# A change to a kernel

A Trainium2 kernel in raw Bass. Each change is traced through the code before it is run; then its result is given, and at the end why.

## The inputs

From the reference program:

~~~python
kernel_name = 'mk_rec_standalone_d1_rec_r8_4ff927'
_drawn_inputs = setup_inputs
def setup_inputs(seed: int=0):
    np.random.seed(seed)
    _w = jnp.asarray
    def _rec_inputs():
        import jax
        import jax.numpy as jnp
        _rk = jax.random.key(seed)
        r_feature_emb = -0.000611745 + 1.00059 * jax.random.normal(jax.random.fold_in(_rk, 1), (512, 39, 64), jnp.float32)
        return r_feature_emb
    r_feature_emb = _rec_inputs()
    def _L0_rec_setup():
        import jax, jax.numpy as jnp
        import numpy as np
        B, F, D = (1024, 39, 64)
        UNITS = [64, 64, 64]
        key = jax.random.key(seed)
        ks = jax.random.split(key, 16)
        inp = {'feature_emb': jax.random.normal(ks[0], (B, F, D), dtype=jnp.float32)}
        for i in range(3):
            inp[f'gw{i + 1}'] = jax.random.normal(ks[1 + i], (D, D), dtype=jnp.float32) * (1.0 / np.sqrt(D))
            inp[f'gb{i + 1}'] = jnp.zeros((D,), dtype=jnp.float32)
        m_prev = F
        for i, u in enumerate(UNITS):
            fan_in = F * m_prev
            inp[f'cw{i + 1}'] = jax.random.normal(ks[5 + i], (u, F, m_prev), dtype=jnp.float32) * (1.0 / np.sqrt(fan_in))
            inp[f'cb{i + 1}'] = jnp.zeros((u,), dtype=jnp.float32)
            m_prev = u
        inp['fcW'] = jax.random.normal(ks[9], (1, sum(UNITS)), dtype=jnp.float32) * (1.0 / np.sqrt(sum(UNITS)))
        inp['fcb'] = jnp.zeros((1,), dtype=jnp.float32)
        return inp
    _L0_rec_all = _L0_rec_setup()
    _L0_rec_in = {k: v for k, v in _L0_rec_all.items() if k in ('gw1', 'gb1', 'gw2', 'gb2', 'gw3', 'gb3', 'cw1', 'cb1', 'cw2', 'cb2', 'cw3', 'cb3', 'fcW', 'fcb')}
    del _L0_rec_all
    return {'r_feature_emb': r_feature_emb, 'L0_rec_gw1': _L0_rec_in['gw1'], 'L0_rec_gb1': _L0_rec_in['gb1'], 'L0_rec_gw2': _L0_rec_in['gw2'], 'L0_rec_gb2': _L0_rec_in['gb2'], 'L0_rec_gw3': _L0_rec_in['gw3'], 'L0_rec_gb3': _L0_rec_in['gb3'], 'L0_rec_cw1': _L0_rec_in['cw1'], 'L0_rec_cb1': _L0_rec_in['cb1'], 'L0_rec_cw2': _L0_rec_in['cw2'], 'L0_rec_cb2': _L0_rec_in['cb2'], 'L0_rec_cw3': _L0_rec_in['cw3'], 'L0_rec_cb3': _L0_rec_in['cb3'], 'L0_rec_fcW': _L0_rec_in['fcW'], 'L0_rec_fcb': _L0_rec_in['fcb']}
def setup_inputs(seed=0):
    import zlib
    import numpy as np
    out = dict(_drawn_inputs(seed))
    spreads = {'L0_rec_gb1': (0.0, 0.1),
     'L0_rec_gb2': (0.0, 0.1),
     'L0_rec_gb3': (0.0, 0.1),
     'L0_rec_cb1': (0.0, 0.1),
     'L0_rec_cb2': (0.0, 0.1),
     'L0_rec_cb3': (0.0, 0.1)}
    factors = {}
    for name, (base, spread) in spreads.items():
        noise = np.random.default_rng([zlib.crc32(name.encode()), seed]).standard_normal(out[name].shape)
        drawn = base * np.exp(spread * noise) if base else spread * noise
        out[name] = jnp.asarray(drawn.astype(out[name].dtype))
    for name, factor in factors.items():
        out[name] = (out[name] * factor).astype(out[name].dtype)
    return out
~~~

## The kernel

This version passes the check below. Lines that stand in the diff are not repeated here, as marked.

~~~python
from contextlib import ExitStack
import numpy as np
import concourse.bass as bass
from concourse import mybir
F32 = mybir.dt.float32
F32R = mybir.dt.float32r
ALU = mybir.AluOpType
ACT = mybir.ActivationFunctionType
AX_X = mybir.AxisListType.X
B, F, D = 512, 39, 64
O = 64
SIDE_B = 8
# ... lines 13 to 58 stand in the diff
        run(Step(n, n), Step(n + 1, n + 1))
    trips = (PAIRS - 1 - first) // BUFS
    with eng.Fori(0, trips) as trip:
        for k in range(BUFS):
            n = first + k
            run(Step(trip * BUFS + n, n, trip), Step(trip * BUFS + n + 1, n + 1, trip))
    for n in range(first + trips * BUFS, last + 1):
        run(Step(n, n), Step(n + 1, n + 1) if n < last else None)
def wait(eng, sem, value):
    if not isinstance(value, int) or value > 0:
        eng.wait_ge(sem, value)
def cin_kernel(nc, x0t, x0h, gw, c1_in, c2_in, cw3, fc3, cols, rows, sel_in, out):
    with ExitStack() as ctx:
        def sb(name, shape, dt=F32):
            return ctx.enter_context(nc.sbuf_tensor(name, shape, dt))
# ... lines 74 to 80 stand in the diff
        w3 = sb("w3", [KH, 2 * O])
        fc3_sb = sb("fc3_sb", [KH, O])
        cols_sb = sb("cols_sb", [128, 7])
        rows_sb = sb("rows_sb", [2, 2 * O + 1])
        sel_raw = sb("sel_raw", [128, J1 * K1 + J2 * K2 + I2 * K2])
        sel = sb("sel", [128, J1 * K1 + J2 * K2 + I2 * K2], F32R)
        hsplit = sb("hsplit", [128, BUFS, 2, 2, N], F32R)
# ... lines 88 to 94 stand in the diff
        x1sum = sb("x1sum", [128, PAIRS * SIDE_B])
        ysum = sb("ysum", [128, PAIRS * SIDE_B])
        x1tot = sb("x1tot", [128, PAIRS * SIDE_B])
        cb1d = sb("cb1d", [128, 1])
        const_row = sb("const_row", [2, O])
# ... lines 100 to 106 stand in the diff
        sel2 = sel[:, J1 * K1:J1 * K1 + J2 * K2].rearrange("k (j p) -> k j p", j=J2)
        sel_x = sel[:, J1 * K1 + J2 * K2:].rearrange("k (i p) -> k i p", i=I2)
        weights_in = sem("weights_in")
        constants_in = sem("constants_in")
        w3_in = sem("w3_in")
        x0t_in = [sem(f"x0t_in{k}") for k in range(BUFS)]
        x0rep_in = [sem(f"x0rep_in{k}") for k in range(BUFS)]
        zeros_done = sem("zeros_done")
        sel_done = sem("sel_done")
        w3_mult = sem("w3_mult")
        w3_done = sem("w3_done")
        h_made = sem("h_made")
        h_head = sem("h_head")
        h_rest = sem("h_rest")
        spread = sem("spread")
        hpool_copied = sem("hpool_copied")
        multiplied = sem("multiplied")
        pool_multiplied = sem("pool_multiplied")
        contracted = sem("contracted")
        x1_head = sem("x1_head")
        x1_rest = sem("x1_rest")
        x1_spread = sem("x1_spread")
        x1_copied = sem("x1_copied")
        g_made = sem("g_made")
        g_copied = sem("g_copied")
        x2_taken = sem("x2_taken")
        sums_done = sem("sums_done")
        prep = sem("prep")
        y_made = sem("y_made")
# ... lines 136 to 162 stand in the diff
            sp.dma_start(rows_sb[:, :], rows[:, :]).then_inc(constants_in, 16)
            cw3_to = x1rep[:, :, :, :].rearrange("p s i n -> p (s i n)")
            sp.dma_start(cw3_to[0:F, :], cw3[:, :]).then_inc(w3_in, 16)
# ... lines 166 to 181 stand in the diff
            sp.wait_ge(y_out, 16)
        @block.tensor
        def _(pe):
            def make_h(q, buf, uses):
                if q == 0:
                    pe.wait_ge(x0t_in[buf], uses * 16)
                bank = misc[q % 2]
                for b in range(QB):
                    for side in range(2):
                        row = side * SIDE_B + q * QB + b
# ... lines 192 to 235 stand in the diff
                        between(i)
            def run(step, following):
                n = step.n
                def spread_two(i):
                    if i == 0:
# ... lines 241 to 253 stand in the diff
                        spread_ahead(t)
                    if t == T_G and step.has2:
# ... lines 256 to 269 stand in the diff
                        make_h(q, m % BUFS, step.trip + m // BUFS + 1)
                    if present and step.static == 0:
                        spread_ahead(t)
                    if t == T_SPREAD and step.has1 and not present:
                        for i in range(I2):
                            spread_two(i)
                    elif present:
                        contract(step, t, spread_two if t == T_SPREAD and step.has1 else None)
            pe.wait_ge(weights_in, 32)
            pe.wait_ge(zeros_done, 4)
            for q in range(QUARTERS):
                if q >= 2:
                    pe.wait_ge(h_rest, q - 1)
                make_h(q, 0, 1)
# ... lines 284 to 291 stand in the diff
            nc.tensor.matmul(misc[1][0:2, 0:PAIRS * SIDE_B], one_sides, ysum[:, :], start=True, stop=False)
            nc.tensor.matmul(misc[1][0:2, 0:PAIRS * SIDE_B], fc1_sides, x1tot[:, :], start=False, stop=True).then_inc(y_made, 1)
        @block.scalar
        def _(act):
            def heads(q, m, buf):
                act.wait_ge(h_made, m * QUARTERS + q + 1)
                cut = slice(q * QB * D, (q + 1) * QB * D)
                for side in range(2):
                    rows_ = slice(side * REST, side * REST + F)
                    src = misc[q % 2][rows_, 0:QB * 3 * D].rearrange("h (b l e) -> h b l e", b=QB, l=3)
                    dst = hsplit[rows_, buf, side, :, cut].rearrange("h l (b e) -> h b l e", b=QB)
                    nc.scalar.copy(dst, src[:, :, 0:2, :])
# ... lines 304 to 329 stand in the diff
                        last.then_inc(x1_head, 1)
                    if t == T_SPREAD and step.has1:
                        if step.static == 0:
                            act.wait_ge(w3_done, 1)
# ... lines 334 to 343 stand in the diff
        def _(dve):
            def rests(q, m, buf):
                dve.wait_ge(h_head, m * QUARTERS + q + 1)
                cut = slice(q * QB * D, (q + 1) * QB * D)
                for side in range(2):
                    here, there = slice(side * REST, side * REST + F), slice((1 - side) * REST, (1 - side) * REST + F)
                    src = misc[q % 2][here, 0:QB * 3 * D].rearrange("h (b l e) -> h b l e", b=QB, l=3)
                    head = hsplit[here, buf, side, :, cut].bitcast(F32).rearrange("h l (b e) -> h b l e", b=QB)
                    rest = hsplit[there, buf, side, :, cut].rearrange("h l (b e) -> h b l e", b=QB)
# ... lines 353 to 377 stand in the diff
                n = step.n
                dve.wait_ge(x1_head, n + 1)
                nc.vector.tensor_reduce(x1sum[:, bass.ds(n * SIDE_B, SIDE_B)], by_row(acc1), AX_X, ALU.add)
                for side in range(2):
                    here, there = slice(side * O, (side + 1) * O), slice((1 - side) * O, (2 - side) * O)
                    last = nc.vector.scalar_tensor_tensor(out=x1split[there, side, :], in0=acc1[here, :], scalar=cb1[here, :],
                                                          in1=x1split[here, side, :].bitcast(F32), op0=ALU.add, op1=ALU.subtract)
                last.then_inc(x1_rest, 1)
            def take_x2(m, end_of_units):
                dve.wait_ge(contracted, end_of_units)
                dve.wait_ge(g_copied, m + 1)
                nc.vector.scalar_tensor_tensor(out=x2g[:, :], in0=acc2[:, :], scalar=cb2, in1=g_sb[:, :],
                                               op0=ALU.add, op1=ALU.mult).then_inc(x2_taken, 1)
                dve.wait_ge(x2_taken, m + 1)
                nc.vector.tensor_reduce(ysum[:, bass.ds(m * SIDE_B, SIDE_B)], by_row(x2g[:, :]), AX_X, ALU.add).then_inc(prep, 1)
            def run(step, following):
                for t in range(UNITS):
                    if t in step.slots:
                        multiply(step, t)
                    if step.static == 0 and t == T_W3:
                        dve.wait_ge(w3_mult, 1)
                        for side in range(2):
                            rows_ = slice(side * REST, side * REST + F)
                            last = nc.vector.tensor_reduce(w3[rows_, side * O:(side + 1) * O], w3_stage()[rows_], AX_X, ALU.add)
# ... lines 402 to 409 stand in the diff
            nc.vector.memset(hsplit[:, :, :, :, :].rearrange("p k s l n -> p (k s l n)").bitcast(F32), 0.0).then_inc(zeros_done, 1)
            nc.vector.memset(h3[:, :, :].rearrange("p k n -> p (k n)"), 0.0).then_inc(zeros_done, 1)
            nc.vector.memset(w3[:, :], 0.0).then_inc(zeros_done, 1)
            dve.wait_ge(weights_in, 32)
            nc.vector.tensor_copy(sel[:, :], sel_raw[:, :]).then_inc(sel_done, 1)
            dve.wait_ge(zeros_done, 4)
            for q in range(QUARTERS):
                rests(q, 0, 0)
            dve.wait_ge(constants_in, 64)
            nc.vector.tensor_tensor(out=const_row[:, :], in0=rows_sb[:, 0:O], in1=rows_sb[:, O:2 * O], op=ALU.mult).then_inc(sel_done, 1)
            dve.wait_ge(sel_done, 2)
            nc.vector.tensor_reduce(const_y[:, 0:1], const_row[:, :], AX_X, ALU.add).then_inc(sel_done, 1)
            dve.wait_ge(sel_done, 3)
            nc.vector.tensor_scalar(const_y[:, 1:2], const_y[:, 0:1], float(D), rows_sb[:, 2 * O:2 * O + 1], ALU.mult, ALU.add).then_inc(sel_done, 1)
# ... lines 424 to 430 stand in the diff
            dve.wait_ge(prep, PAIRS + 1)
            nc.vector.tensor_copy(const_row[:, 0:1], const_y[:, 1:2]).then_inc(sums_done, 1)
            dve.wait_ge(y_made, 1)
            dve.wait_ge(sums_done, 1)
            nc.vector.tensor_scalar(y_sb[:, :], misc[1][0:2, 0:PAIRS * SIDE_B], const_row[:, 0:1], None, ALU.add).then_inc(y_done, 1)
        @block.gpsimd
        def _(pool):
            stage = w3_stage()
            pool.wait_ge(w3_in, 64)
# ... lines 440 to 458 stand in the diff
    from concourse.bass_utils import run_bass_kernel_spmd
    p = {k: np.asarray(v) for k, v in inputs.items()}
# ... lines 461 to 470 stand in the diff
    cw3 = p["L0_rec_cw3"].transpose(1, 2, 0).reshape(F, -1)
    cols = np.zeros((128, 7), np.float32)
    for side in range(2):
        half = slice(side * O, (side + 1) * O)
        cols[half, 0], cols[half, 1], cols[half, 2] = p["L0_rec_cb1"], p["L0_rec_cb2"], fc[0, O:2 * O]
        cols[half, 3 + side], cols[half, 5 + side] = fc[0, :O], 1.0
    rows = np.stack([np.concatenate([fc[0, 2 * O:], p["L0_rec_cb3"], p["L0_rec_fcb"]])] * 2)
# ... lines 478 to 491 stand in the diff
    nc = bacc.Bacc("TRN2", target_bir_lowering=False, num_devices=1)
    args = [nc.dram_tensor(f"{k}_dram", a.shape, mybir.dt.from_np(a.dtype), kind="ExternalInput").ap() for k, a in arrays.items()]
    y = nc.dram_tensor("y_dram", (B, 1), F32, kind="ExternalOutput").ap()
    cin_kernel(nc, *args, y)
    result = run_bass_kernel_spmd(nc, [{f"{k}_dram": a for k, a in arrays.items()}], core_ids=[0])
    return result.results[0]["y_dram"]
~~~

## The check

Each version is built for the chip and then run in the instruction-level simulator with its race detector on. The run must end, and the outputs must be finite and agree with the reference within bounds. A version can fail by a data race, a semaphore race, a deadlock, NaN or inf, wrong values, a read of memory that it has not written, or a refusal by the build. The simulator fills memory that was never written with NaN and refuses most reads of bytes that still belong to an earlier tile.

## Change 1, to the kernel above

~~~diff
--- before.py
+++ after.py
@@ -13,46 +13,56 @@
 N = SIDE_B * D
 PAIRS = B // (2 * SIDE_B)
 U1, V1 = 6, 20
-J1, I1 = -(-F // U1), -(-F // V1)
-V1_STARTS = (0, F - V1)
+J1, I1 = -(-F // V1), -(-F // U1)
+GROUPS = ((0, 4), (4, 3))
+GROUP = 4
 U2, V2 = 8, 16
 J2, I2 = -(-F // U2), O // V2
 K1, K2 = U1 * V1, U2 * V2
 REST = 64
 KH = REST + F
 POOL_TILES = 2
-ORDER = [(1, 0), (1, 1), (2, 0), (1, 2), (1, 3), (2, 1), (1, 4), (1, 5), (2, 2), (1, 6), (2, 3), (2, 4)]
+UNITS1, UNITS2 = len(GROUPS) * J1, J2
+ORDER = [(1, 0), (1, 1), (2, 0), (1, 2), (2, 1), (2, 2), (1, 3), (2, 3), (2, 4)]
 UNITS = len(ORDER)
 T_X2 = 1
-T_W3 = 7
 T_G = 2
-T_H = 4
-T_X1 = 10
-T_SPREAD = 11
+T_H = 3
+T_X1 = 7
+T_SPREAD = 8
+T_W3 = 3
+T_LAST1 = ORDER.index((1, UNITS1 - 1))
 QUARTERS = 4
 QB = SIDE_B // QUARTERS
 SPREADS = 2 * I2
 BUFS = 3
-assert UNITS % BUFS == 0 and UNITS % 2 == 0 and J1 + J2 == UNITS
+assert UNITS % BUFS == 0 and UNITS1 + UNITS2 == UNITS
+def tiles_of(layer, number):
+    if layer == 2:
+        return number, 0, I2
+    group, j = divmod(number, J1)
+    return j, *GROUPS[group]
 class Step:
     def __init__(self, n, static, trip=0):
         self.n, self.static, self.trip = n, static, trip
         self.has1 = static < PAIRS
         self.has2 = static >= 1
         self.has_h = static + 1 < PAIRS
+        self.t_h = T_H if static else 0
         self.slots = [t for t, (layer, _) in enumerate(ORDER) if (layer == 1 and self.has1) or (layer == 2 and self.has2)]
-        self.before = 0 if static == 0 else (n - 1) * UNITS + J1
-        self.before_static = 0 if static == 0 else (static - 1) * UNITS + J1
+        self.before = 0 if static == 0 else (n - 1) * UNITS + UNITS1
+        self.before_static = 0 if static == 0 else (static - 1) * UNITS + UNITS1
     def unit(self, t):
         k = self.slots.index(t)
         return (*ORDER[t], self.before + k, self.before_static + k)
-def ahead(step, following, t):
-    k = step.slots.index(t) + 2
+def side_ahead(step, following, t, sides):
+    units, side = divmod(sides, 2)
+    k = step.slots.index(t) + units
     if k < len(step.slots):
-        return step, step.unit(step.slots[k])
+        return step, step.unit(step.slots[k]), side
     if following is None:
-        return None, None
-    return following, following.unit(following.slots[k - len(step.slots)])
+        return None
+    return following, following.unit(following.slots[k - len(step.slots)]), side
 def steps_of(eng, run, last=PAIRS):
     first = 2
     for n in range(first):
@@ -74,7 +84,7 @@
         def sem(name):
             return ctx.enter_context(nc.semaphore(name))
         x0t_sb = sb("x0t_sb", [D + 1, BUFS, 2 * SIDE_B * F])
-        x0rep = sb("x0rep", [K1, BUFS, I1, 2 * N])
+        x0rep = sb("x0rep", [K1, BUFS, GROUP, 2 * N])
         gw_sb = sb("gw_sb", [D + 1, 3 * D])
         c1 = sb("c1", [K1, J1, I1, O])
         c2 = sb("c2", [K2, J2, I2, O])
@@ -88,7 +98,7 @@
         h3 = sb("h3", [KH, BUFS, N])
         x1split = sb("x1split", [128, 2, N], F32R)
         x1rep = sb("x1rep", [K2, 2, I2, N])
-        hpool = sb("hpool", [K2, 2, N])
+        hpool = sb("hpool", [K2, BUFS, N])
         prod = sb("prod", [128, BUFS, 2, I2, N])
         g_sb = sb("g_sb", [128, N])
         x2g = sb("x2g", [128, N])
@@ -100,7 +110,7 @@
         const_y = sb("const_y", [2, 2])
         y_sb = sb("y_sb", [2, PAIRS * SIDE_B])
         ps = ctx.enter_context(nc.psum_tensor("ps", [128, 8, N], F32))
-        acc1, acc2, misc = ps[:, 4, :], ps[:, 5, :], (ps[:, 6, :], ps[:, 7, :])
+        acc1, acc2, misc, g_bank = ps[:, 3, :], ps[:, 4, :], (ps[:, 5, :], ps[:, 6, :], ps[:, 7, :]), ps[:, 7, :]
         cb1, cb2, fc2 = cols_sb[:, 0:1], cols_sb[:, 1:2], cols_sb[:, 2:3]
         fc1_sides, one_sides = cols_sb[:, 3:5], cols_sb[:, 5:7]
         sel1 = sel[:, 0:J1 * K1].rearrange("k (j p) -> k j p", j=J1)
@@ -136,27 +146,46 @@
         y_done = sem("y_done")
         y_out = sem("y_out")
         def rep_bank(u, side):
-            return ps[:, 2 * (u % 2) + side, :]
+            return ps[:, (2 * u + side) % BUFS, :]
         def w3_stage():
             return x1rep[0:KH, :, :, :].rearrange("p s i n -> p (s i n)").rearrange("p (m o) -> p m o", o=O)
+        def x0_group(eng, step, number, side):
+            group, j = divmod(number, J1)
+            g = len(GROUPS) * step.static + group
+            if j == 0:
+                eng.wait_ge(x0rep_in[g % BUFS], (step.trip * len(GROUPS) + g // BUFS + 1) * (16 * U1))
+            return x0rep[:, g % BUFS, 0:GROUPS[group][1], side * N:(side + 1) * N]
         block = ctx.enter_context(nc.Block())
         @block.sync
         def _(sp):
-            def load_pair(m, buf, free_units):
-                if free_units is not None:
+            def unit_number(n, t):
+                return t if isinstance(n, int) and n == 0 else (n - 1) * UNITS + UNITS1 + t
+            def load_x0t(m, buf, reused):
+                if reused:
                     sp.wait_ge(h_made, (m - BUFS + 1) * QUARTERS)
                 sp.dma_start(x0t_sb[0:D, buf, :], x0t[:, bass.ds(m * (2 * SIDE_B * F), 2 * SIDE_B * F)]).then_inc(x0t_in[buf], 16)
-                if free_units is not None:
-                    sp.wait_ge(multiplied, 2 * free_units)
-                for i, v0 in enumerate(V1_STARTS):
-                    for u in range(U1):
-                        sp.dma_start(x0rep[u * V1:(u + 1) * V1, buf, i, :],
-                                     x0h[v0:v0 + V1, bass.ds(m * (2 * N), 2 * N)]).then_inc(x0rep_in[buf], 16)
-            def layer1_end(n):
-                return J1 if isinstance(n, int) and n == 0 else (n - 1) * UNITS + J1 + ORDER.index((1, J1 - 1)) + 1
+            def load_group(m, group, buf, last_reader):
+                if last_reader is not None:
+                    sp.wait_ge(multiplied, 2 * (last_reader + 1))
+                    sp.wait_ge(pool_multiplied, last_reader + 1)
+                i0, tiles = GROUPS[group]
+                for u in range(U1):
+                    rows_ = x0h.rearrange("(i u) n -> u i n", u=U1)[u, i0:i0 + tiles, bass.ds(m * (2 * N), 2 * N)]
+                    sp.dma_start(x0rep[u * V1:(u + 1) * V1, buf, 0:tiles, :],
+                                 rows_.unsqueeze(0).to_broadcast([V1, tiles, 2 * N])).then_inc(x0rep_in[buf], 16)
+            def load_pair(m, static):
+                load_x0t(m, static % BUFS, static >= BUFS)
+                if static == 2:
+                    before0, before1 = unit_number(0, UNITS1 - 1), unit_number(1, 1)
+                else:
+                    before0, before1 = unit_number(m - 2, T_LAST1), unit_number(m - 1, 1)
+                load_group(m, 0, 2 * static % BUFS, before0)
+                load_group(m, 1, (2 * static + 1) % BUFS, before1)
             sp.dma_start(gw_sb[:, :], gw[:, :]).then_inc(weights_in, 16)
             sp.dma_start(sel_raw[:, :], sel_in[:, :]).then_inc(weights_in, 16)
-            load_pair(0, 0, None)
+            load_x0t(0, 0, False)
+            load_x0t(1, 1, False)
+            load_group(0, 0, 0, None)
             sp.dma_start(c1[:, :, :, :].rearrange("p j i o -> p (j i o)"), c1_in[:, :]).then_inc(constants_in, 16)
             sp.dma_start(cols_sb[:, :], cols[:, :]).then_inc(constants_in, 16)
             sp.dma_start(c2[:, :, :, :].rearrange("p j i o -> p (j i o)"), c2_in[:, :]).then_inc(constants_in, 16)
@@ -166,16 +195,16 @@
             sp.dma_start(cw3_to[F:REST, :], cw3[0:REST - F, :]).then_inc(w3_in, 16)
             sp.dma_start(cw3_to[REST:KH, :], cw3[:, :]).then_inc(w3_in, 16)
             sp.dma_start(fc3_sb[:, :], fc3[:, :].to_broadcast([KH, O])).then_inc(w3_in, 16)
-            load_pair(1, 1, None)
-            load_pair(2, 2, None)
-            load_pair(3, 0, layer1_end(0))
-            trips = (PAIRS - 4) // BUFS
+            load_group(0, 1, 1, None)
+            load_group(1, 0, 2, None)
+            load_group(1, 1, 0, unit_number(0, 1))
+            load_pair(2, 2)
+            trips = (PAIRS - 3) // BUFS
             with sp.Fori(0, trips) as trip:
                 for k in range(BUFS):
-                    m = trip * BUFS + 4 + k
-                    load_pair(m, (4 + k) % BUFS, layer1_end(m - BUFS))
-            for m in range(4 + trips * BUFS, PAIRS):
-                load_pair(m, m % BUFS, layer1_end(m - BUFS))
+                    load_pair(trip * BUFS + 3 + k, 3 + k)
+            for m in range(3 + trips * BUFS, PAIRS):
+                load_pair(m, m)
             sp.wait_ge(y_done, 1)
             sp.dma_start(out.rearrange("(n s b) o -> s n (b o)", s=2, b=SIDE_B),
                          y_sb[:, :].rearrange("s (n b) -> s n b", b=SIDE_B)).then_inc(y_out, 16)
@@ -192,44 +221,45 @@
                         last = nc.tensor.matmul(bank[side * REST:side * REST + F, b * 3 * D:(b + 1) * 3 * D],
                                                 x0t_sb[:, buf, row * F:(row + 1) * F], gw_sb[:, :], start=True, stop=True)
                 last.then_inc(h_made, 1)
-            def spread_h(step, unit):
-                layer, j, u, us = unit
+            def spread_h(step, unit, side):
+                layer, number, u, us = unit
                 pair_static = step.static if layer == 1 else step.static - 1
-                for side in range(2):
-                    wait(pe, multiplied, 2 * (u - 2) + side + 1)
-                    lhs = sel1[0:KH, j, :] if layer == 1 else sel2[0:KH, j, :]
-                    k = K1 if layer == 1 else K2
-                    nc.tensor.matmul(rep_bank(us, side)[0:k, :], lhs, hsplit[0:KH, pair_static % BUFS, side, layer - 1, :],
-                                     start=True, stop=True).then_inc(spread, 1)
-            def spread_x1(k, n):
+                if layer == 1 and number == 0 and side == 0:
+                    pe.wait_ge(h_rest, (step.n + 1) * QUARTERS)
+                wait(pe, multiplied, 2 * u + side - BUFS + 1)
+                j, k = tiles_of(layer, number)[0], (K1, K2)[layer - 1]
+                lhs = (sel1, sel2)[layer - 1][0:KH, j, :]
+                nc.tensor.matmul(rep_bank(us, side)[0:k, :], lhs, hsplit[0:KH, pair_static % BUFS, side, layer - 1, :],
+                                 start=True, stop=True).then_inc(spread, 1)
+            def spread_x1(k):
                 side, i = divmod(k, I2)
-                nc.tensor.matmul(misc[1 - k % 2][:, :], sel_x[:, i, :], x1split[:, side, :], start=True, stop=True).then_inc(x1_spread, 1)
+                nc.tensor.matmul(misc[k % 3][:, :], sel_x[:, i, :], x1split[:, side, :], start=True, stop=True).then_inc(x1_spread, 1)
             def before_spread_x1(k, step):
                 n = step.n
-                if k >= 2:
-                    pe.wait_ge(x1_copied, n * SPREADS + k - 1)
-                elif k == 1 and step.has2:
+                if k >= 3:
+                    pe.wait_ge(x1_copied, n * SPREADS + k - 2)
+                elif k == 2 and step.has2:
                     pe.wait_ge(g_copied, n)
-                elif step.has_h:
-                    pe.wait_ge(h_rest, (n + 1) * QUARTERS + (QUARTERS if k == 0 else QUARTERS - 1))
+                elif k < 2 and step.has_h:
+                    pe.wait_ge(h_rest, (n + 1) * QUARTERS + QUARTERS - 1 + k)
                 else:
-                    wait(pe, x1_copied, n * SPREADS - 1 + k)
+                    wait(pe, x1_copied, n * SPREADS)
             def contract(step, t, between):
-                layer, j, u, us = step.unit(t)
-                acc, c, tiles, k = (acc1, c1, I1, K1) if layer == 1 else (acc2, c2, I2, K2)
-                units = J1 if layer == 1 else J2
-                if j == 0:
+                layer, number, u, us = step.unit(t)
+                j, i0, tiles = tiles_of(layer, number)
+                acc, c, k, units = (acc1, c1, K1, UNITS1) if layer == 1 else (acc2, c2, K2, UNITS2)
+                if number == 0:
                     if layer == 1:
                         wait(pe, x1_rest, step.n)
                     else:
                         wait(pe, x2_taken, step.n - 1)
                 pe.wait_ge(multiplied, 2 * (u + 1))
                 for i in range(tiles):
-                    if layer == 2 and i == (0 if between else I2 - POOL_TILES):
-                        pe.wait_ge(pool_multiplied, (step.n - 1) * J2 + j + 1)
+                    if i == (0 if between else tiles - POOL_TILES):
+                        pe.wait_ge(pool_multiplied, u + 1)
                     for side in range(2):
-                        last = nc.tensor.matmul(acc[side * O:(side + 1) * O, :], c[:, j, i, :], prod[0:k, us % BUFS, side, i, :],
-                                                start=(j == 0 and i == 0), stop=(j == units - 1 and i == tiles - 1))
+                        last = nc.tensor.matmul(acc[side * O:(side + 1) * O, :], c[:, j, i0 + i, :], prod[0:k, us % BUFS, side, i, :],
+                                                start=(number == 0 and i == 0), stop=(number == units - 1 and i == tiles - 1))
                     if i == tiles - 1:
                         last.then_inc(contracted, 1)
                     if between:
@@ -241,13 +271,12 @@
                         pe.wait_ge(x1_rest, n + 1)
                     for k in (2 * i, 2 * i + 1):
                         before_spread_x1(k, step)
-                        spread_x1(k, n)
+                        spread_x1(k)
                 def spread_ahead(t):
-                    other, unit = ahead(step, following, t)
-                    if unit is not None:
-                        if unit[:2] == (1, 0):
-                            pe.wait_ge(h_rest, (other.n + 1) * QUARTERS)
-                        spread_h(other, unit)
+                    for sides in (BUFS, BUFS + 1):
+                        found = side_ahead(step, following, t, sides)
+                        if found:
+                            spread_h(*found)
                 for t in range(UNITS):
                     present = t in step.slots
                     if present and step.static > 0:
@@ -256,14 +285,12 @@
                         if step.static == 1:
                             pe.wait_ge(w3_done, 1)
                         pe.wait_ge(x1_copied, n * SPREADS)
-                        nc.tensor.matmul(misc[0][:, :], w3[:, :], h3[0:KH, (step.static - 1) % BUFS, :],
+                        nc.tensor.matmul(g_bank, w3[:, :], h3[0:KH, (step.static - 1) % BUFS, :],
                                          start=True, stop=True).then_inc(g_made, 1)
-                    if T_H <= t < T_H + QUARTERS and step.has_h:
-                        q = t - T_H
-                        if q == 0:
-                            wait(pe, g_copied, n)
-                        elif q == 1:
-                            wait(pe, x1_copied, n * SPREADS - 1)
+                    if step.t_h <= t < step.t_h + QUARTERS and step.has_h:
+                        q = t - step.t_h
+                        if q < 2:
+                            wait(pe, x1_copied, n * SPREADS)
                         else:
                             pe.wait_ge(h_rest, (n + 1) * QUARTERS + q - 1)
                         m = step.static + 1
@@ -284,8 +311,8 @@
             pe.wait_ge(sel_done, 1)
             pe.wait_ge(h_rest, QUARTERS)
             first = Step(0, 0)
-            spread_h(first, first.unit(0))
-            spread_h(first, first.unit(1))
+            for side in range(BUFS):
+                spread_h(first, first.unit(side // 2), side % 2)
             pe.wait_ge(constants_in, 64)
             steps_of(pe, run)
             pe.wait_ge(sums_done, 1)
@@ -304,26 +331,26 @@
                     last = nc.scalar.copy(h3[rows_, buf, cut].rearrange("h (b e) -> h b e", b=QB), src[:, :, 2, :])
                 last.then_inc(h_head, 1)
             def copy_for_pool(step, unit):
-                layer, j, u, us = unit
-                k = (step.n - 1) * J2 + j
+                layer, number, u, us = unit
+                k = (K1, K2)[layer - 1]
                 act.wait_ge(spread, 2 * (u + 1))
-                wait(act, pool_multiplied, k if j == 0 else k - 1)
-                nc.scalar.copy(hpool[:, j % 2, :], rep_bank(us, 1)).then_inc(hpool_copied, 1)
+                wait(act, pool_multiplied, u - BUFS + 1)
+                nc.scalar.copy(hpool[0:k, us % BUFS, :], rep_bank(us, 1)[0:k, :]).then_inc(hpool_copied, 1)
             def run(step, following):
                 n = step.n
                 for t in range(UNITS):
                     if t in step.slots:
-                        other, unit = ahead(step, following, t)
-                        if unit is not None and unit[0] == 2:
-                            copy_for_pool(other, unit)
+                        found = side_ahead(step, following, t, BUFS)
+                        if found:
+                            copy_for_pool(*found[0:2])
                     if t == T_G and step.has2:
                         act.wait_ge(g_made, n)
                         wait(act, x2_taken, n - 1)
-                        nc.scalar.activation(g_sb[:, :], misc[0][:, :], ACT.Identity, bias=fc2).then_inc(g_copied, 1)
-                    if T_H <= t < T_H + QUARTERS and step.has_h:
-                        heads(t - T_H, n + 1, (step.static + 1) % BUFS)
-                    if t == T_X1 - 1 and step.has1:
-                        act.wait_ge(contracted, step.unit(9)[2] + 1)
+                        nc.scalar.activation(g_sb[:, :], g_bank, ACT.Identity, bias=fc2).then_inc(g_copied, 1)
+                    if step.t_h <= t < step.t_h + QUARTERS and step.has_h:
+                        heads(t - step.t_h, n + 1, (step.static + 1) % BUFS)
+                    if t == T_LAST1 and step.has1:
+                        act.wait_ge(contracted, step.unit(T_LAST1)[2] + 1)
                         for side in range(2):
                             half = slice(side * O, (side + 1) * O)
                             last = nc.scalar.activation(x1split[half, side, :], acc1[half, :], ACT.Identity, bias=cb1[half, :])
@@ -334,10 +361,12 @@
                         for k in range(SPREADS):
                             side, i = divmod(k, I2)
                             act.wait_ge(x1_spread, n * SPREADS + k + 1)
-                            nc.scalar.copy(x1rep[:, side, i, :], misc[1 - k % 2][:, :]).then_inc(x1_copied, 1)
+                            nc.scalar.copy(x1rep[:, side, i, :], misc[k % 3][:, :]).then_inc(x1_copied, 1)
             act.wait_ge(zeros_done, 4)
             for q in range(QUARTERS):
                 heads(q, 0, 0)
+            first = Step(0, 0)
+            copy_for_pool(first, first.unit(0))
             act.wait_ge(constants_in, 64)
             steps_of(act, run)
         @block.vector
@@ -353,25 +382,23 @@
                     last = nc.vector.tensor_tensor(out=rest, in0=src[:, :, 0:2, :], in1=head, op=ALU.subtract)
                 last.then_inc(h_rest, 1)
             def multiply(step, t):
-                layer, j, u, us = step.unit(t)
-                if layer == 1 and j == 0:
-                    m = step.static
-                    dve.wait_ge(x0rep_in[m % BUFS], (step.trip + m // BUFS + 1) * (16 * I1 * U1))
-                if layer == 2 and j == 0:
+                layer, number, u, us = step.unit(t)
+                j, i0, tiles = tiles_of(layer, number)
+                k = (K1, K2)[layer - 1]
+                if number == 0 and layer == 2:
                     dve.wait_ge(x1_copied, step.n * SPREADS)
                 wait(dve, contracted, u - BUFS + 1)
                 for side in range(2):
+                    own = tiles - side * POOL_TILES
                     dve.wait_ge(spread, 2 * u + side + 1)
                     if layer == 1:
-                        k, tiles = K1, I1
-                        x = x0rep[:, step.static % BUFS, :, side * N:(side + 1) * N]
+                        x = x0_group(dve, step, number, side)[:, 0:own, :]
                     else:
-                        k, tiles = K2, I2 - side * POOL_TILES
-                        x = x1rep[:, side, 0:tiles, :]
-                        if side == 1:
-                            dve.wait_ge(hpool_copied, (step.n - 1) * J2 + j + 1)
-                    h = rep_bank(us, side)[0:k, :].unsqueeze(1).to_broadcast([k, tiles, N])
-                    nc.vector.tensor_tensor(out=prod[0:k, us % BUFS, side, 0:tiles, :], in0=h, in1=x, op=ALU.mult).then_inc(multiplied, 1)
+                        x = x1rep[:, side, 0:own, :]
+                    if side == 1:
+                        dve.wait_ge(hpool_copied, u + 1)
+                    h = rep_bank(us, side)[0:k, :].unsqueeze(1).to_broadcast([k, own, N])
+                    nc.vector.tensor_tensor(out=prod[0:k, us % BUFS, side, 0:own, :], in0=h, in1=x, op=ALU.mult).then_inc(multiplied, 1)
             def by_row(ap):
                 return ap.rearrange("p (b e) -> p b e", e=D)
             def take_x1(step):
@@ -402,8 +429,8 @@
                         last.then_inc(w3_done, 1)
                     if t == T_X2 and step.static >= 2:
                         take_x2(step.n - 2, step.before)
-                    if T_H < t <= T_H + QUARTERS and step.has_h:
-                        rests(t - 1 - T_H, step.n + 1, (step.static + 1) % BUFS)
+                    if step.t_h < t <= step.t_h + QUARTERS and step.has_h:
+                        rests(t - 1 - step.t_h, step.n + 1, (step.static + 1) % BUFS)
                     if t == T_X1 and step.has1:
                         take_x1(step)
             nc.vector.memset(x0t_sb[D:D + 1, :, :].rearrange("p k n -> p (k n)"), 1.0).then_inc(zeros_done, 1)
@@ -424,7 +451,7 @@
             nc.vector.tensor_scalar(cb1d[:, :], cb1, float(D), None, ALU.mult).then_inc(sel_done, 1)
             steps_of(dve, run)
             last_step = Step(PAIRS, PAIRS)
-            take_x2(PAIRS - 1, last_step.before + J2)
+            take_x2(PAIRS - 1, last_step.before + UNITS2)
             dve.wait_ge(sel_done, 5)
             dve.wait_ge(x1_rest, PAIRS)
             nc.vector.tensor_scalar(x1tot[:, :], x1sum[:, :], cb1d[:, :], None, ALU.add).then_inc(prep, 1)
@@ -440,19 +467,21 @@
             nc.gpsimd.tensor_tensor(out=stage, in0=stage, in1=fc3_sb[:, :].unsqueeze(1).to_broadcast([KH, O, O]),
                                     op=ALU.mult).then_inc(w3_mult, 1)
             def run(step, following):
-                if not step.has2:
-                    return
                 for t in step.slots:
-                    layer, j, u, us = step.unit(t)
+                    layer, number, u, us = step.unit(t)
+                    j, i0, tiles = tiles_of(layer, number)
+                    k = (K1, K2)[layer - 1]
                     if layer == 1:
-                        continue
-                    if j == 0:
-                        pool.wait_ge(x1_copied, step.n * SPREADS)
-                    pool.wait_ge(contracted, u - BUFS + 1)
-                    pool.wait_ge(hpool_copied, (step.n - 1) * J2 + j + 1)
-                    h = hpool[:, j % 2, :].unsqueeze(1).to_broadcast([K2, POOL_TILES, N])
-                    nc.gpsimd.tensor_tensor(out=prod[:, us % BUFS, 1, I2 - POOL_TILES:I2, :], in0=h,
-                                            in1=x1rep[:, 1, I2 - POOL_TILES:I2, :], op=ALU.mult).then_inc(pool_multiplied, 1)
+                        x = x0_group(pool, step, number, 1)
+                    else:
+                        if number == 0:
+                            pool.wait_ge(x1_copied, step.n * SPREADS)
+                        x = x1rep[:, 1, :, :]
+                    wait(pool, contracted, u - BUFS + 1)
+                    pool.wait_ge(hpool_copied, u + 1)
+                    h = hpool[0:k, us % BUFS, :].unsqueeze(1).to_broadcast([k, POOL_TILES, N])
+                    nc.gpsimd.tensor_tensor(out=prod[0:k, us % BUFS, 1, tiles - POOL_TILES:tiles, :], in0=h,
+                                            in1=x[:, tiles - POOL_TILES:tiles, :], op=ALU.mult).then_inc(pool_multiplied, 1)
             steps_of(pool, run)
 def kernel(**inputs):
     import concourse.bacc as bacc
@@ -461,10 +490,11 @@
     x0, fc = p["r_feature_emb"], p["L0_rec_fcW"]
     gw = np.concatenate([np.concatenate([p[f"L0_rec_gw{l}"], p[f"L0_rec_gb{l}"][None]], 0) for l in (1, 2, 3)], 1)
     w = p["L0_rec_cw1"].transpose(1, 2, 0)
-    c1 = np.zeros((J1 * U1, I1, V1, O), np.float32)
-    c1[:F, 0] = w[:, :V1]
-    c1[:F, 1, 2 * V1 - F:] = w[:, V1:]
-    c1 = c1.reshape(J1, U1, I1, V1, O).transpose(1, 3, 0, 2, 4).reshape(K1, -1)
+    c1 = np.zeros((J1 * V1, I1 * U1, O), np.float32)
+    c1[:F, :F] = w
+    c1 = c1.reshape(J1, V1, I1, U1, O).transpose(3, 1, 0, 2, 4).reshape(K1, -1)
+    x0h = np.zeros((I1 * U1, B * D), np.float32)
+    x0h[:F] = x0.transpose(1, 0, 2).reshape(F, -1)
     c2 = np.zeros((J2 * U2, I2, V2, O), np.float32)
     c2[:F] = p["L0_rec_cw2"].transpose(1, 2, 0).reshape(F, I2, V2, O)
     c2 = c2.reshape(J2, U2, I2, V2, O).transpose(1, 3, 0, 2, 4).reshape(K2, -1)
@@ -478,14 +508,14 @@
     sel1, sel2, sel_x = (np.zeros((128, n, k), np.float32) for n, k in ((J1, K1), (J2, K2), (I2, K2)))
     for h in range(F):
         for row in (h, REST + h):
-            sel1[row, h // U1, (h % U1) * V1:(h % U1 + 1) * V1] = 1.0
+            sel1[row, h // V1, h % V1::V1] = 1.0
             sel2[row, h // U2, (h % U2) * V2:(h % U2 + 1) * V2] = 1.0
     for m in range(O):
         for row in (m, REST + m):
             sel_x[row, m // V2, m % V2::V2] = 1.0
     sel = np.concatenate([a.reshape(128, -1) for a in (sel1, sel2, sel_x)], 1)
     arrays = {
-        "x0t": x0.transpose(2, 0, 1).reshape(D, -1), "x0h": x0.transpose(1, 0, 2).reshape(F, -1), "gw": gw, "c1": c1,
+        "x0t": x0.transpose(2, 0, 1).reshape(D, -1), "x0h": x0h, "gw": gw, "c1": c1,
         "c2": c2, "cw3": cw3, "fc3": fc[:, 2 * O:], "cols": cols, "rows": rows, "sel": sel,
     }
     arrays = {k: np.ascontiguousarray(v) for k, v in arrays.items()}
~~~

### Trace

1. The diff, hunk by hunk.
   - Constants: J1=2, I1=7, GROUPS (0,4),(4,3), UNITS1=4, UNITS2=5, UNITS=9, and a nine-slot ORDER. `T_LAST1`=6, `T_X1`=7, `T_SPREAD`=8, `T_W3`=3. New `tiles_of`, `t_h`, `side_ahead`.
   - Buffers: `x0rep` becomes [120,3,4,1024] and `hpool` gets three slots.
   - PSUM: rep banks 0-2, acc1 3, acc2 4, misc 5,6,7, and g_bank is bank 7.
   - `x0_group`, and SP loads per group into `x0rep_in[g%3]`.
   - PE: `spread_h` per side, `spread_x1` over three banks, `contract` over groups, and `make_h` waits.
   - ACT: `copy_for_pool` for every unit. DVE: side 1 always leaves two tiles to Pool. Pool: now also layer 1.
   - Host: c1, x0h and sel1 re-laid.

2. Space. x0rep is 49152 bytes per partition, prod 49152, hsplit 24576, x1rep 16384, x0t 7488, h3 6144, hpool 6144, and the two sel arrays 11136. The rest is about 23 KB, so the sum is near 194 KB in decimal bytes, against about 208 KiB (212992) usable. It fits.

3. Layout. `sel1[row, h // V1, h % V1::V1]` puts h=20j+v on partitions 20u+v. The load puts x0 row 6i+u on partitions 20u..20u+19 by `(i u) n -> u i n`. c1 is reshaped (J1,V1,I1,U1,O) and transposed (3,1,0,2,4), so partition (u,v) has columns (j,i,o). All three agree. h=39 has a zero selector and a zero weight. x0h has 42 rows and rows 39-41 are zeros, so nothing reads past the end. K1 is still 120.

4. Unit numbering. Step 0 has slots [0,1,3,6], units 0-3. Step 1 begins at 4 and step 2 at 13. Step 31 has 274-282, and step 32 starts at 283 with five units, 288 in all. The final `take_x2` waits for `last_step.before + UNITS2` = 288. One loop trip adds 27 units and 54 sides, both divisible by 3, so static prod, hpool and rep indices stay valid.

5. x0rep loads. Group g=2m+group uses buffer g%3, whose former owner is g-3.
   - g=3 waits for unit 1, the last reader of g=0.
   - g=4 waits for unit 3. g=5 waits for `unit_number(1, 1)`=5, pair 1 slot 1.
   - m=3: g=6 waits for `unit_number(1,6)`=10, the last reader of g=3. g=7 waits for pair 2 slot 1.
   - m=30 and 31 follow the same rule after 9 trips.

   Both `multiplied` and `pool_multiplied` are waited, so Pool's new reads are covered. Reader counts: six DMAs of 16 give 96 per load. For n=29 seen from trip 8, static 5, the count is 16+3+1=20; from static 29 it is 58//3+1=20. Can a later load's increments fill an earlier wait? No: it is issued only after the former group's readers finished, hence after their waits.

6. x0t. Pairs 0, 1, 2 load unconditionally into buffers 0, 1, 2. m=3 waits h_made 4, which is pair 0 complete. Pair 1 is issued early because step 0 has `t_h`=0.

7. Rep banks. Side number s=2u+side goes to bank s%3. The initial spreads are s=0,1,2, then unit u issues 2u+3 and 2u+4. The wait `2 * u + side - BUFS + 1` equals s-2, so side s-3 has been multiplied. ACT also reads side-1 banks: does PE wait for ACT? DVE waits `hpool_copied, u + 1` before its side 1 multiply, so `multiplied` covers the ACT read and also keeps ACT and DVE off one bank. While ACT copies s=2u+3 from bank 2u%3, DVE may be on s=2u+1 or 2u+2, other banks.

8. hpool and prod. ACT waits `pool_multiplied` ≥ u-2, freeing unit u-3. DVE and Pool wait contracted ≥ u-2. In `contract`, a three-tile group waits for Pool at i=1. DVE side 1 wrote tile 0 and Pool tiles 1 and 2. A four-tile group waits at i=2. The fourth slot of a three-tile group is never read. All tiles read are written.

9. Step 0 progress. At t=0 PE makes h q0, then spreads s=3 after multiplied 1; ACT copies unit 1 and does heads(0). At t=2 PE waits h_rest 5, which DVE gives at t=1. At t=3 PE makes q3, spreads s=7 after multiplied 5, then s=8 belongs to pair 1 and waits h_rest 8. ACT at t=3 needs spread 8 first; s=7 is the eighth spread and precedes that wait. ACT then does heads(3), and DVE reaches t=4 for rests(3). DVE's `w3_mult` wait at t=3 depends only on Pool's first work and on SP loads without waits. No cycle.

10. Middle step n. The t=2 g matmul waits x1_copied 8n, met in step n-1. make_h at t=5 and 6 waits rests two quarters back, done at DVE t=4 and 5. At t=6 ACT copies slot 7's unit, does heads(3), then waits for PE's contraction of slot 6. At t=7 PE spreads slot 8 side 1, then waits h_rest 4(n+2); DVE's rests(3) at t=7 comes after a multiply whose hpool copy ACT made at t=6, and before take_x1. At t=8 ACT needs the next unit 0 side 1, spread at the head of PE's slot 8. Closed.

11. misc banks. k=0 and 1 take banks 5 and 6, last held by q=2 and q=3; `h_rest` ≥ 4(n+1)+3+k matches. k=2 takes bank 7 and waits g_copied n. k≥3 waits x1_copied 8n+k-2, which is k-3 copied. Without has_h (n=31), `x1_copied, n * SPREADS` covers k<2. Step 0, k=2 finds bank 7 unused. The g matmul and make_h q<2 wait for all eight copies. The final y matmul uses bank 6, whose copies PE awaited in step 32.

12. x1rep. ACT overwrites it after x1_spread, and PE issues those spreads inside slot 8's contraction, after `multiplied` 2(u+1) and, with `between`, Pool's u+1 at i=0. Both readers are finished. In step 0, `w3_done` guards the staging data; DVE produces it at t=3.

13. acc and hsplit. acc1 restarts after x1_rest n, and acc2 at t=2 after x2_taken n-1, given at DVE t=1. The start flag is only on number 0, tile 0; the sides lie on partitions 0-63 and 64-127, different quadrants. hsplit slot (n+1)%3 was last read for pair n-2 in step n-1. The later h_made follows those matmuls, since the Trainium skill's TensorE page says matmuls complete in program order. h3 follows likewise.

14. Operand legality. Pool touches only prod, hpool, x0rep, x1rep and fc3_sb, all SBUF. DVE takes one PSUM input. The DMA destination steps partitions only in dim 0 and its repeat is on the source, which the DMA page allows. Names removed (`V1_STARTS`, `layer1_end`, `ahead`) have no remaining use in the printed lines.

15. Weighing. No fault was found. The riskiest new access is the ACT read of a rep bank that PE reuses three sides later, closed by `dve.wait_ge(hpool_copied, u + 1)`. Next is x0rep reuse, closed by `pool.wait`-side progress through `sp.wait_ge(pool_multiplied, last_reader + 1)`. The forecast is a pass; the remaining doubt is the builder's handling of the rearranged, register-offset broadcast source.

Verdict before the run: it passes the check (chance of passing: 88 in 100).

### Result

The version passed the check.

## Why change 1 passed

A near version deadlocked:

~~~text
DeadlockException: Deadlock detected!
simulate(): machine quiescent with 16 timeline(s) still parked — deadlock:
  core 0 I-2106: parked on SemWait { wait: SyncWait { sync_type: semaphore, id: 113, ant_name: Some("h_made"), wait_mode: sem_ge_imm, wait_value: Some(6), wait_reg: None }, receive_overhead_ns: 8 }
  core 0 I-2913: parked on SemWait { wait: SyncWait { sync_type: semaphore, id: 114, ant_name: Some("h_head"), wait_mode: sem_ge_imm, wait_value: Some(6), wait_reg: None }, receive_overhead_ns: 7 }
[cut]
~~~

From that version to this one (the hunks that bear on the fault; 2 others are left out):

~~~diff
--- before.py
+++ after.py
@@ -49,4 +49,5 @@
         self.has2 = static >= 1
         self.has_h = static + 1 < PAIRS
+        self.t_h = T_H if static else 0
         self.slots = [t for t, (layer, _) in enumerate(ORDER) if (layer == 1 and self.has1) or (layer == 2 and self.has2)]
         self.before = 0 if static == 0 else (n - 1) * UNITS + UNITS1
@@ -287,6 +288,6 @@
                         nc.tensor.matmul(g_bank, w3[:, :], h3[0:KH, (step.static - 1) % BUFS, :],
                                          start=True, stop=True).then_inc(g_made, 1)
-                    if T_H <= t < T_H + QUARTERS and step.has_h:
-                        q = t - T_H
+                    if step.t_h <= t < step.t_h + QUARTERS and step.has_h:
+                        q = t - step.t_h
                         if q < 2:
                             wait(pe, x1_copied, n * SPREADS)
@@ -347,6 +348,6 @@
                         wait(act, x2_taken, n - 1)
                         nc.scalar.activation(g_sb[:, :], g_bank, ACT.Identity, bias=fc2).then_inc(g_copied, 1)
-                    if T_H <= t < T_H + QUARTERS and step.has_h:
-                        heads(t - T_H, n + 1, (step.static + 1) % BUFS)
+                    if step.t_h <= t < step.t_h + QUARTERS and step.has_h:
+                        heads(t - step.t_h, n + 1, (step.static + 1) % BUFS)
                     if t == T_LAST1 and step.has1:
                         act.wait_ge(contracted, step.unit(T_LAST1)[2] + 1)
@@ -429,6 +430,6 @@
                     if t == T_X2 and step.static >= 2:
                         take_x2(step.n - 2, step.before)
-                    if T_H < t <= T_H + QUARTERS and step.has_h:
-                        rests(t - 1 - T_H, step.n + 1, (step.static + 1) % BUFS)
+                    if step.t_h < t <= step.t_h + QUARTERS and step.has_h:
+                        rests(t - 1 - step.t_h, step.n + 1, (step.static + 1) % BUFS)
                     if t == T_X1 and step.has1:
                         take_x1(step)
~~~

Step 0 has only the slots [0,1,3,6]. At t=3, `side_ahead` with `BUFS + 1` sides gives index 2+2=4, past the last slot, so PE spreads pair 1's first side. `spread_h` then runs `pe.wait_ge(h_rest, (step.n + 1) * QUARTERS)` with n=1, which needs h_rest 8. All four quarters of pair 1 must therefore be made before that point in PE's program.

`self.t_h = T_H if static else 0` keeps this right. In step 0 PE issues `make_h` at t=0 to 3, before `spread_ahead(t)`, and ACT and DVE use the same `t_h`.

In the near version step 0 began at T_H=3. PE had made only quarter 0 (h_made 5) when it met the wait for h_rest 8, and quarters 1 to 3 stood behind that wait. The message fits: one instruction is parked on h_made 6, which is ACT's `heads` for pair 1, q=1. Another is parked on h_head 6, DVE's `rests` for the same quarter. PE's own park is in the cut part, so it is likely, not shown.

The deciding rule comes from the code: a wait must not precede, in one engine's program, work its value needs. The early `load_x0t(1, 1, False)` clears no wait in this cycle: the park on h_head 6 lies past DVE's wait for h_head 5, so quarter 0 of pair 1 had been made and its x0t load had arrived.

On a chip. No chip run of this version is shown, and a pass in the simulator leaves that open.

The trace in hindsight. Step 9 decided it: it follows PE to t=3, names the h_rest 8 wait, and shows q3 made first, with ACT and DVE able to finish. Step 6 ties the early pair 1 load to `t_h`. Step 10 checks the same wait at t=7 in a middle step, after q3 at t=6; its issue order for static above 0 is printed, since `spread_ahead(t)` stands under `if present and step.static > 0:`, ahead of `make_h`. Step 15 ranks rep-bank and x0rep reuse as riskiest rather than this wait, though step 9 had closed it. The pass settles for the simulator the doubt in step 15 over the build's handling of the broadcast source.

To carry over. When a change lengthens an engine's look-ahead or thins the slots of the first step, check that step by itself: every wait pulled forward must come after the work on that same engine which its value depends on.
